# A change to a kernel

A Trainium2 kernel in raw Bass. Each change is traced through the code before it is run; then its result is given, and at the end why.

## The inputs

From the reference program:

~~~python
kernel_name = 'mk_adaln_d4_jaxref_r8_b0dc43'
~~~

The reference program's inputs, by name, type and shape:

~~~text
L0_attn_x: float32 [16, 256, 128]
L0_attn_w_qkv: float32 [128, 384]
L0_attn_w_out: float32 [128, 128]
L0_attn_bandha_gate: float32 [16, 8]
L0_ffn_gate_w: float32 [64, 128]
L0_ffn_gate_bias: float32 [64]
L0_ffn_w_gate: float32 [64, 128, 64]
L0_ffn_w_up: float32 [64, 128, 64]
L0_ffn_w_down: float32 [64, 64, 128]
L0_c: float32 [16, 128]
L0_wmod: float32 [128, 768]
L1_attn_Wq: float32 [128, 256]
L1_attn_Wk: float32 [128, 256]
L1_attn_Wv: float32 [128, 256]
L1_attn_Wo: float32 [256, 128]
L1_attn_lambda_q1: float32 [16, 8]
L1_attn_lambda_k1: float32 [16, 8]
L1_attn_lambda_q2: float32 [16, 8]
L1_attn_lambda_k2: float32 [16, 8]
L1_attn_rms_scale: float32 [16]
L1_ffn_Wfc_s: float32 [128, 512]
L1_ffn_bfc_s: float32 [512]
L1_ffn_Wproj_s: float32 [512, 128]
L1_ffn_bproj_s: float32 [128]
L1_ffn_Wr: float32 [128, 8]
L1_ffn_Wfc: float32 [8, 128, 512]
L1_ffn_bfc: float32 [8, 512]
L1_ffn_Wproj: float32 [8, 512, 128]
L1_ffn_bproj: float32 [8, 128]
L1_c: float32 [16, 128]
L1_wmod: float32 [128, 768]
L2_attn_Wq: float32 [128, 128]
L2_attn_bq: float32 [128]
L2_attn_Wk: float32 [8, 128]
L2_attn_Wv: float32 [8, 128]
L2_attn_bv: float32 [8]
L2_attn_Wo: float32 [128, 128]
L2_attn_bo: float32 [128]
L2_ffn_g1: float32 [128]
L2_ffn_g2: float32 [128]
L2_ffn_wq: float32 [128, 128]
L2_ffn_wk: float32 [128, 32]
L2_ffn_wv: float32 [128, 32]
L2_ffn_wo: float32 [128, 128]
L2_ffn_gate: float32 [128, 4]
L2_ffn_w1: float32 [4, 128, 384]
L2_ffn_w2: float32 [4, 384, 128]
L2_ffn_w3: float32 [4, 128, 384]
L2_c: float32 [16, 128]
L2_wmod: float32 [128, 768]
L3_attn_ln1_w: float32 [128]
L3_attn_ln1_b: float32 [128]
L3_attn_wq: float32 [128, 128]
L3_attn_bq: float32 [128]
L3_attn_wk: float32 [128, 128]
L3_attn_bk: float32 [128]
L3_attn_wv: float32 [128, 128]
L3_attn_bv: float32 [128]
L3_attn_wo: float32 [128, 128]
L3_attn_bo: float32 [128]
L3_attn_ln2_w: float32 [128]
L3_attn_ln2_b: float32 [128]
L3_attn_fc_w: float32 [128, 512]
L3_attn_fc_b: float32 [512]
L3_attn_proj_w: float32 [512, 128]
L3_attn_proj_b: float32 [128]
L3_ffn_w_router: float32 [8, 128]
L3_ffn_w1: float32 [8, 128, 176]
L3_ffn_w2: float32 [8, 176, 128]
L3_ffn_w3: float32 [8, 128, 176]
L3_c: float32 [16, 128]
L3_wmod: float32 [128, 768]
~~~

## The kernel

This version passes the check below. Parts that the changes do not touch are left out, as marked.

~~~python
from contextlib import ExitStack
import numpy as np
import concourse.bass as bass
from concourse import mybir
P = 128
F32 = mybir.dt.float32
BF16 = mybir.dt.bfloat16
ALU = mybir.AluOpType
ACT = mybir.ActivationFunctionType
AX = mybir.AxisListType.X
NB, T, D = 16, 256, 128
NTOK = NB * T
# ... lines 13 to 18 left out
C_ID, C_MEAN, C_TRI, C_COS, C_SIN = 0, 128, 256, 384, 640
# ... lines 20 to 37 left out
    up, lo = np.array([2.0 ** 36, 2.0 ** -17, 0.0]), np.array([0.0, -2.0 ** -16, -2.0 ** 37])
# ... lines 39 to 54 left out
        self.nc, self.ctx, self.ins = nc, ctx, ins
# ... lines 56 to 59 left out
        self.XT = self.sb("XT", [P, NTOK])
        self.HT = self.sb("HT", [P, NTOK])
        self.CST = self.sb("CST", [P, C_END])
        self.MOD = self.sb("MOD", [P, 4, 6, NB])
# ... lines 64 to 66 left out
        self.bank = [ctx.enter_context(nc.psum_tensor(f"bank{i}", [P, 512], F32)) for i in range(8)]
        self.ID = self.CST[:, C_ID:C_ID + P]
        self.MEAN = self.CST[:, C_MEAN:C_MEAN + P]
    def sb(self, name, shape, dt=F32, ctx=None):
        return (ctx or self.ctx).enter_context(self.nc.sbuf_tensor(name, shape, dt))
    def sem(self, name):
        if name not in self.sems:
            self.sems[name] = self.ctx.enter_context(self.nc.semaphore(name))
        return self.sems[name]
def start_phase(c, x_in):
    nc, b = c.nc, c.bank
    G = 4
# ... lines 79 to 85 left out
        XS = c.sb("XS", [P, NG, G, D], ctx=ctx)
# ... lines 87 to 89 left out
        x_turned, x_copied = c.sem("x_turned"), c.sem("x_copied")
        xv = x_in.rearrange("b (g p) d -> p (b g) d", p=P)
        block = ctx.enter_context(nc.Block())
        @block.sync
        def _(sp):
            sp.dma_start(c.CST[:, :], c.ins["consts"]).then_inc(const_in, 16)
            for g in range(NG):
                sp.dma_start(XS[:, g, :, :], xv[:, g * G:(g + 1) * G, :]).then_inc(x_landed[g], 16)
        @block.scalar
        def _(act):
            for l in range(4):
                act.dma_start(CT[:, l, :], c.ins[f"cT{l}"]).then_inc(mod_in, 16)
                act.dma_start(WM[:, l, :], c.ins[f"wmod{l}"]).then_inc(mod_in, 16)
            act.wait_ge(mod_in, 16 * 8)
            nc.scalar.activation(SC[:, :, :], CT[:, :, :], ACT.Silu).then_inc(silu_ready, 1)
        @block.gpsimd
        def _(pool):
            nc.gpsimd.memset(c.HALF[:, :], -0.5).then_inc(const_ready, 1)
            nc.gpsimd.memset(c.ONES[:, :], 1.0).then_inc(const_ready, 1)
        @block.tensor
        def _(pe):
            pe.wait_ge(const_in, 16)
            for g in range(NG):
                pe.wait_ge(x_landed[g], 16)
                if g >= 2:
                    pe.wait_ge(x_copied, g - 1)
                for k in range(G):
                    m = pe.transpose(b[g % 2][:, k * P:(k + 1) * P], XS[:, g, k, :], c.ID)
                m.then_inc(x_turned, 1)
            pe.wait_ge(silu_ready, 1)
            for l in range(4):
                for j in range(6):
                    m = pe.matmul(b[2][:, (l * 6 + j) * NB:(l * 6 + j + 1) * NB],
                                  WM[:, l, j * D:(j + 1) * D], SC[:, l, :], start=True, stop=True)
            m.then_inc(mod_mm, 1)
# ... lines 125 to 146 left out
    G = 4
# ... lines 148 to 150 left out
        XS = c.sb("XO", [P, NG, G, D], ctx=ctx)
        o_turned, o_copied, o_out = c.sem("o_turned"), c.sem("o_copied"), c.sem("o_out")
        block = ctx.enter_context(nc.Block())
        @block.tensor
        def _(pe):
            for g in range(NG):
                if g >= 2:
                    pe.wait_ge(o_copied, g - 1)
                for k in range(G):
                    t = g * G + k
                    m = pe.transpose(b[g % 2][:, k * P:(k + 1) * P], c.XT[:, t * P:(t + 1) * P], c.ID)
                m.then_inc(o_turned, 1)
        @block.vector
        def _(v):
            for g in range(NG):
                v.wait_ge(o_turned, g + 1)
                v.tensor_copy(XS[:, g, :, :].rearrange("p k d -> p (k d)"), b[g % 2][:, :]).then_inc(o_copied, 1)
        @block.sync
        def _(sp):
            for g in range(NG):
                sp.wait_ge(o_copied, g + 1)
                sp.dma_start(ov[:, g * G:(g + 1) * G, :], XS[:, g, :, :]).then_inc(o_out, 16)
            sp.wait_ge(o_out, 16 * NG)
class Signal:
    def __init__(self, sem):
        self.sem, self.base, self.per = sem, 0, 1
    def value(self, b, k=None):
        return b * self.per + (self.base + (self.per if k is None else k))
def after(eng, signal, b, k=None):
    value = signal.value(b, k)
    if not isinstance(value, int) or value > 0:
        eng.wait_ge(signal.sem, value)
def signals(c, **per):
    found = []
    for name, n in per.items():
        s = c.free.pop() if c.free else Signal(c.sem(name))
        s.per = n
        found.append(s)
    return found
def close(c, found, n=NB):
    for s in found:
        s.base += n * s.per
    c.free.extend(reversed(found))
def attention_phase(c, cfg):
    nc, bank = c.nc, c.bank
# ... lines 196 to 206 left out
    NS = NU // PK
    SV = HV if PK == 1 or HV == 16 else 2 * HV
    KROWS = P if causal else FREE
    R2 = cfg["CW"] // P
# ... lines 211 to 221 left out
        sb = lambda name, shape, dt=F32: c.sb(cfg["name"] + name, shape, dt, ctx)
# ... lines 223 to 255 left out
            LS, LE, NLAM = sb("LS", [P, 2, 16]), sb("LE", [P, 2, 16]), sb("NLAM", [P, 16])
            CSQ = sb("CSQ", [P, 2, 16, VW])
            CM, CR = sb("CM", [P, 2, 16]), sb("CR", [P, 2, 16])
        w_in, zeroed, vx_ones, sg_ready, sgm_ready, gate_mm, gate_ready, ls_ready, le_ready, lam_ready = (
            c.sem(cfg["name"][0:2] + n) if n in ("w_in", "zeroed", "vx_ones") else c.sem(n)
            for n in ("w_in", "zeroed", "vx_ones", "sg_ready", "sgm_ready", "gate_mm", "gate_ready",
                      "ls_ready", "le_ready", "lam_ready"))
        rows_in, rows_ready = c.sem(cfg["name"][0:2] + "rows_in"), c.sem(cfg["name"][0:2] + "rows_ready")
        S = signals(c, mean_ready=int(centered), xc_ready=int(centered), sq_ready=1, var_ready=1, ve_ready=1, rs_ready=1, dg_ready=1, bc_ready=1,
                    xn_ready=1, h_ready=1, qk_ready=QK, qk_copied=QK, half_ready=int(bool(rope)), rope_ready=int(bool(rope)),
                    hi_ready=R, res_ready=R, mid_ready=R, lo_ready=R, high_sent=32, mid_sent=32, parts_sent=16 * 10, high_sent_1=32 * (R - 1), mid_sent_1=32 * (R - 1), parts_sent_1=16 * 8 * (R - 1),
                    v_ready=1, v_copied=1, s_ready=NH, s_used=NH, nmq_ready=4 * int(causal), mt_ready=2, mhi_ready=2, mlo_ready=2, go=2,
                    st_ready=NH, p_ready=NH, pv_done=NU, ct_ready=NS, t_ready=NS, rc_ready=NS, cx_ready=NS,
                    dif_ready=2 * NS * DF, csq_ready=DF, cm_ready=2 * DF, cr_ready=DF, cxn_ready=DF,
# ... lines 270 to 296 left out
        tok = lambda b: slice(b * T, (b + 1) * T) if isinstance(b, int) else bass.ds(b * T, T)
        one = lambda b: slice(b, b + 1) if isinstance(b, int) else bass.ds(b, 1)
# ... lines 299 to 333 left out
        block = ctx.enter_context(nc.Block())
# ... lines 335 to 794 left out
def tok(b, n=T):
    return slice(b * n, (b + 1) * n) if isinstance(b, int) else bass.ds(b * n, n)
def one(b):
    return slice(b, b + 1) if isinstance(b, int) else bass.ds(b, 1)
def norm_phase(c, cfg, NT, LG=None, prefetch=()):
    nc, bank, SRC, centered = c.nc, c.bank, cfg["nsrc"], cfg["ncentered"]
    E = cfg.get("E", 0) if LG is not None else 0
    with ExitStack() as ctx:
        sb = lambda name, shape, dt=F32: c.sb(cfg["name"] + "n" + name, shape, dt, ctx)
# ... lines 804 to 807 left out
        S = signals(c, n_mean=int(centered), n_xc=int(centered), n_sq=1, n_var=1, n_ve=1, n_rs=1, n_dg=1, n_bc=1, n_xn=1,
                    n_h=1, n_copied=1, n_logits=int(E > 0), n_lg=int(E > 0))
        mean, xc, sq, var, ve, rs, dg, bc, xn, hr, copied, logits, lg = S
        w_in = c.sem(cfg["name"] + "n_w_in")
# ... lines 812 to 822 left out
        block = ctx.enter_context(nc.Block())
        @block.sync
        def _(sp):
            for dst, src in loads:
                sp.dma_start(dst, c.ins[src]).then_inc(w_in, 16)
            for dst, src, sem in prefetch:
                sp.dma_start(dst, c.ins[src]).then_inc(sem, 16)
# ... lines 830 to 868 left out
        def _(pool):
            def step(t, m):
                if has(-1, t):
                    d = (m - 1) % 2
                    after(pool, ve, t - 1)
                    after(pool, dg, t - 3)
                    nc.gpsimd.tensor_tensor(RS[:, d, :], VE[:, d, :], c.HALF[:, 0:2], ALU.pow).then_inc(rs.sem, 1)
            steps(pool, step)
        @block.scalar
        def _(act):
            def step(t, m):
                if has(0, t):
                    if centered:
                        after(act, xc, t)
                    after(act, var, t - 2)
                    nc.scalar.activation(SQ[:, m % 2, :], XC[:, m, :] if centered else SRC[:, tok(t)], ACT.Square).then_inc(sq.sem, 1)
                if has(-4, t):
                    after(act, hr, t - 4)
                    nc.scalar.copy(NT[:, tok(t - 4)], H[:, m % 4, :]).then_inc(copied.sem, 1)
            steps(act, step)
# ... lines 889 to 933 left out
NT_TILES = NTOK // P
def combine_phase(c, cfg, LG, CB3, CBF):
    nc, bank, E, name = c.nc, c.bank, cfg["E"], cfg["name"]
    N = NT_TILES
    G = 8
    with ExitStack() as ctx:
        sb = lambda nm, shape, dt=F32: c.sb(name + "c" + nm, shape, dt, ctx)
        PB, W = sb("PB", [P, N, E]), sb("W", [P, N, E])
        R1, R2, R3, R4 = (sb(f"R{k}", [P, N]) for k in range(4))
        GG = G if E == 64 else E
        KEY = sb("KEY", [P, N, GG])
        RK, SELG, CMP = sb("RK", [P, N, GG]), sb("SELG", [P, N, GG]), sb("CMP", [P, N, GG, GG])
# ... lines 946 to 949 left out
        if E == 64:
# ... lines 951 to 953 left out
            RUN = sb("RUN", [P, N, E])
# ... lines 955 to 958 left out
        block = ctx.enter_context(nc.Block())
        bc3 = lambda a, n: a.unsqueeze(2).to_broadcast([P, N, n])
        loads = [(BIAS[:, :], "rbias")] if E == 64 else []
        @block.sync
        def _(sp):
            for dst, src in loads:
                sp.dma_start(dst, c.ins[src]).then_inc(r_in, 16)
        @block.gpsimd
        def _(pool):
            nc.gpsimd.memset(CB3[:, :, :], 0.0).then_inc(r_z, 1)
# ... lines 969 to 1013 left out
        def _(v):
            count = [b0["step"]]
            def then(ins):
                count[0] += 1
                ins.then_inc(r_step, 1)
                v.wait_ge(r_step, count[0])
# ... lines 1020 to 1071 left out
            else:
# ... lines 1073 to 1079 left out
                if cfg["renorm"]:
# ... lines 1081 to 1083 left out
                    v.tensor_tensor(W[:, :, :], PB[:, :, :], bc3(R4[:, :], E), ALU.mult).then_inc(r_val, 1)
                else:
                    v.tensor_tensor(W[:, :, :], KEY[:, :, :], SELG[:, :, :], ALU.mult).then_inc(r_val, 1)
            c.counts["step"] = count[0]
            v.wait_ge(r_z, b0["z"] + 1)
            for k in range(NK + 1):
# ... lines 1090 to 1096 left out
                if k >= 1:
                    pl, t = piece(k - 1)
                    v.wait_ge(r_tm, b0["tm"] + k)
                    v.tensor_tensor(CB3[64:64 + EP, pl, t], TR[0:EP, k % 2, :], TM[0:EP, k % 2, :], ALU.subtract).then_inc(r_lo, 1)
# ... lines 1101 to 1104 left out
def experts_phase(c, cfg, NT, W1, W3, W2, CB3, CBF, w_in, nw):
    nc, bank, name = c.nc, c.bank, cfg["name"]
    NCH, sel, glu, fn = cfg["NCH"], cfg["sel"], cfg["glu"], cfg["fn"]
    F = 512
    NI = NTOK // F
    new = [s is not None and (m == 0 or sel[m - 1] != s) for m, s in enumerate(sel)]
    NBC = sum(new)
    kth = [sum(new[:m + 1]) - 1 for m in range(NCH)]
    gated = [s is not None for s in sel]
    NGT = sum(gated)
# ... lines 1115 to 1118 left out
    with ExitStack() as ctx:
        sb = lambda nm, shape, dt=F32: c.sb(name + "e" + nm, shape, dt, ctx)
        SG, HS, T1 = sb("SG", [P, 2, F]), sb("HS", [P, 4, F]), sb("T1", [P, F])
        SELB = sb("SELB", [P, max(NBC, 1), P], BF16)
        COL, FB, BPJ, TMP = sb("COL", [P, 1]), sb("FB", [P, NCH]), sb("BPJ", [8, P]), sb("TMP", [P, T])
# ... lines 1124 to 1129 left out
        S = signals(c, e_g=NCH, e_u=NCH * int(glu), e_act=NCH, e_bc=NBC, e_t1=NCH * int(glu), e_hs=NGT, e_dn=NCH,
# ... lines 1131 to 1137 left out
        def steps(eng, step):
            for i in range(2):
                step(i, i)
            with eng.Fori(0, (NI - 2) // 2) as k:
                for j in range(2):
                    step(k * 2 + (2 + j), j)
        block = ctx.enter_context(nc.Block())
        @block.sync
        def _(sp):
            for dst, src in small:
                sp.dma_start(dst, c.ins[src]).then_inc(s_in, 16)
        @block.gpsimd
# ... lines 1150 to 1155 stand in the diff
            pe.wait_ge(s_in, 16 * len(small))
            if NBC:
                pe.wait_ge(sel_in, 16)
            def up(i, j, m):
                q = (j * NCH + m) % 2
                x = NT[:, tok(i, F)]
                after(pe, act_done, i, m - 1)
                pe.matmul(bank[q][:, :], W1[:, m * P:(m + 1) * P], x, start=True, stop=True).then_inc(g_ready.sem, 1)
                if glu:
                    after(pe, t1_ready, i, m - 1)
# ... lines 1166 to 1175 left out
            def down(i, j, m):
# ... lines 1177 to 1184 left out
                if m == NCH - 1 and CBF is not None:
                    pe.matmul(bank[6 + j][:, :], BPJ[:, :], CBF[:, tok(i, F)], start=False, stop=True).then_inc(y_ready.sem, 1)
# ... lines 1187 to 1197 left out
        def _(act):
            act.wait_ge(s_in, 16 * len(small))
            def step(i, j):
                for m in range(NCH):
                    q = (j * NCH + m) % 2
                    after(act, g_ready, i, m + 1)
                    if glu:
                        after(act, t1_ready, i, m - 1)
                    elif gated[m]:
                        after(act, hs_ready, i - 1 if m == 0 else i, gi[(m - 1) % NCH])
                    if not gated[m]:
                        slot_used(act, i, m)
                    dst = HS[:, m % 4, :] if not gated[m] else SG[:, q, :]
                    nc.scalar.activation(dst, bank[q][:, :], fn, bias=FB[:, m:m + 1] if cfg.get("hbias") else 0.0)\
                        .then_inc(act_done.sem, 1)
            steps(act, step)
        @block.vector
        def _(v):
            v.wait_ge(s_in, 16 * len(small))
            def finish(i, j):
                after(v, y_ready if CBF is not None else dn_done, i)
                for n in range(2):
# ... lines 1220 to 1222 left out
                    if cfg.get("ybias") or cfg.get("plus"):
                        after(v, y_used, i, n)
                        if cfg.get("plus"):
                            v.scalar_tensor_tensor(TMP[:, :], y, COL[:, 0:1], c.HT[:, tok(b)], ALU.add, ALU.add).then_inc(y_tmp.sem, 1)
# ... lines 1227 to 1252 left out
def linear_attention_phase(c, NT):
    nc, bank = c.nc, c.bank
    N = NT_TILES
    with ExitStack() as ctx:
        sb = lambda nm, shape, dt=F32: c.sb("l" + nm, shape, dt, ctx)
        WQKV, BIAS, WO, BO = sb("WQKV", [P, 384]), sb("BIAS", [1, 384]), sb("WO", [P, P]), sb("BO", [P, 1])
        X, V, RL, EX, FQK = sb("X", [P, 2, P]), sb("V", [P, 2, P]), sb("RL", [P, 256]), sb("EX", [P, 256]), sb("F", [P, 2, 256])
# ... lines 1260 to 1262 left out
        w_in = c.sem("l_w_in")
        S = signals(c, l_x=1, l_p=1, l_v=1, l_rl=1, l_ex=1, l_f=1, l_m1=1, l_kv=1, l_ks=1, l_m2=1, l_num=1,
# ... lines 1265 to 1276 left out
        block = ctx.enter_context(nc.Block())
        @block.sync
        def _(sp):
            for dst, src in loads:
                sp.dma_start(dst, c.ins[src]).then_inc(w_in, 16)
# ... lines 1282 to 1321 left out
        def _(pool):
            def step(t, p):
                if has(1, t):
                    b, j = t + 1, 1 - p
                    fk = FQK[:, j, P:2 * P].rearrange("p (h d) -> p d h", d=8).unsqueeze(2).to_broadcast([P, 8, 8, 16])
                    vv = V[:, j, :].rearrange("p (h e) -> p e h", e=8).unsqueeze(1).to_broadcast([P, 8, 8, 16])
                    after(pool, vr, b)
                    after(pool, fr, b)
                    after(pool, kv, b - 2)
                    nc.gpsimd.tensor_tensor(M1[:, j, :, :, :], fk, vv, ALU.mult).then_inc(m1.sem, 1)
            steps(pool, step)
# ... lines 1333 to 1378 left out
def ffn(c, cfg):
    with ExitStack() as ctx:
        sb = lambda nm, shape, dt=F32: c.sb(cfg["name"] + nm, shape, dt, ctx)
        NCH, E = cfg["NCH"], cfg.get("E")
        NT = sb("NT", [P, NTOK])
        W1, W2 = sb("W1", [P, NCH * P]), sb("W2", [P, NCH, P])
        W3 = sb("W3", [P, NCH * P]) if cfg["glu"] else None
        w_in = c.sem(cfg["name"] + "w_in")
# ... lines 1387 to 1390 left out
        CBF = sb("CBF", [8, NTOK]) if cfg.get("ebias") else None
# ... lines 1392 to 1397 left out
def sparse_ffn(c, cfg):
    nc, bank = c.nc, c.bank
    E, N, CAP = 64, NT_TILES, cfg["CAP"]
    G, NQ, AHEAD = 8, 16, 8
    ROW, DUMMY = D + E, P
    NC4 = N // 4
    with ExitStack() as outer:
        ob = lambda nm, shape, dt=F32: c.sb("s" + nm, shape, dt, outer)
        W13, W2 = ob("W13", [P, E, P]), ob("W2", [P, E // 2, P])
        IDX = ob("IDX", [P, E], mybir.dt.int32)
        w_in = c.sem("s_w_in")
        XW = nc.dram_tensor("rows_and_weights", (DUMMY + NTOK, ROW), F32, kind="Internal").ap()
        ACC = [nc.dram_tensor(f"sums{a}", (DUMMY + NTOK, D), F32, kind="Internal").ap() for a in range(2)]
        token_rows = lambda a: a[DUMMY:DUMMY + NTOK, :].rearrange("(p n) d -> p n d", p=P)
        NT = c.HT
        with ExitStack() as ctx:
            sb = lambda nm, shape, dt=F32: c.sb("r" + nm, shape, dt, ctx)
            LG = sb("LG", [P, N, E])
            norm_phase(c, cfg, NT, LG, [(W13[:, :, :].rearrange("p e x -> p (e x)"), "w13_0", w_in),
                                        (W2[:, :, :].rearrange("p e x -> p (e x)"), cfg["w2"], w_in)])
            XTM, ZT = sb("XTM", [P, N, ROW]), sb("ZT", [P, D])
            PB, SFC, T1 = sb("PB", [P, N, E]), sb("SFC", [P, N, E]), sb("T1", [P, N, E])
            BIAS, M8 = sb("BIAS", [P, E]), sb("M8", [P, N, 8])
            M1, M2, CNT, GB, KEY, RK, SELG = (sb(nm, [P, N, 8]) for nm in ("M1", "M2", "CNT", "GB", "KEY", "RK", "SELG"))
            CMP = sb("CMP", [P, N, G, G])
            R1, R2 = sb("R1", [P, N]), sb("R2", [P, N])
            SEL, RUN = sb("SEL", [P, N, E], BF16), sb("RUN", [P, N, E], BF16)
            LOW, ONE = sb("LOW", [P, P], BF16), sb("ONE", [P, P], BF16)
# ... lines 1426 to 1429 left out
            TAB = sb("TAB", [P, 28])
# ... lines 1431 to 1459 left out
            def _(pool):
                nc.gpsimd.memset(ZT[:, :], 0.0).then_inc(zeroed.sem, 1)
                nc.gpsimd.memset(RUN[:, 0, :], 0.0).then_inc(zeroed.sem, 1)
                nc.gpsimd.memset(ONE[:, :], 1.0).then_inc(zeroed.sem, 1)
                nc.gpsimd.tensor_copy(LOW[:, :], c.CST[:, C_TRI:C_TRI + P]).then_inc(zeroed.sem, 1)
            @block.scalar
            def _(act):
                nc.scalar.activation(PB[:, :, :], LG[:, :, :], ACT.Sigmoid).then_inc(pb_ready.sem, 1)
                for g in range(8):
                    after(act, x_turned, 0, g + 1)
                    nc.scalar.copy(XTM[:, 4 * g:4 * g + 4, 0:D], bank[g % 2][:, :].rearrange("p (n d) -> p n d", n=4)).then_inc(x_copied.sem, 1)
# ... lines 1471 to 1501 left out
                def then(ins):
                    count[0] += 1
                    ins.then_inc(step_done.sem, 1)
                    after(v, step_done, 0, count[0])
# ... lines 1506 to 1590 left out
        with ExitStack() as ctx:
            sb = lambda nm, shape, dt=F32: c.sb("x" + nm, shape, dt, ctx)
            XG, XT4, SG, HM = sb("XG", [P, AHEAD, 4, ROW]), sb("XGT", [P, 2, 4, P]), sb("SG", [P, 2, 4, 64]), sb("HM", [P, 2, 4, 64])
            HTR, Y, LD = sb("HTR", [P, 2, 2, P]), sb("Y", [P, 4, 4, D]), sb("LD", [P, 2, N, D])
            LS = sb("LS", [P, 2, 4, D])
# ... lines 1596 to 1598 left out
            rows_in, added, sums_in = [c.sem(f"s_rows{k}") for k in range(AHEAD)], [c.sem(f"s_added{a}") for a in range(2)], S2[0:8]
# ... lines 1600 to 1602 left out
            def _(pool):
                def gather(e):
                    q = e // 4
                    nc.gpsimd.indirect_dma_start(XG[:, q % AHEAD, e % 4, :], None, XW[:, :], bass.IndirectOffsetOnAxis(IDX[:, e:e + 1], 0),
                                                 bounds_check=DUMMY + NTOK - 1, oob_is_err=True).then_inc(rows_in[q % AHEAD], 16)
                def scatter(e):
                    if e >= 2:
                        pool.wait_ge(added[e % 2], 16 * (e // 2))
                    nc.gpsimd.indirect_dma_start(ACC[e % 2][:, :], bass.IndirectOffsetOnAxis(IDX[:, e:e + 1], 0), Y[:, e // 4 % 4, e % 4, :], None,
                                                 bounds_check=DUMMY + NTOK - 1, oob_is_err=True, compute_op=ALU.add).then_inc(added[e % 2], 16)
# ... lines 1613 to 1621 left out
            def _(pe):
# ... lines 1623 to 1657 left out
                for g in range(8):
# ... lines 1659 to 1663 left out
                    mm.then_inc(sum_turned.sem, 1)
            @block.scalar
            def _(act):
                for t in range(NQ + 1):
                    q = t
                    if q < NQ:
                        after(act, turned, 0, q + 1)
                        if q >= 2:
                            after(act, up_done, 0, q - 1)
                        nc.scalar.copy(XT4[:, q % 2, :, :].rearrange("p k t -> p (k t)"), bank[q % 2][:, :]).then_inc(turned_copied.sem, 1)
                    q = t - 1
                    if q >= 0:
                        after(act, up_done, 0, q + 1)
                        if q >= 2:
                            after(act, h_done, 0, q - 1)
                        nc.scalar.activation(SG[:, q % 2, :, :], bank[2 + q % 2][:, :].rearrange("p (k x) -> p k x", k=4)[:, :, 0:64], ACT.Silu)\
                            .then_inc(silu_done.sem, 1)
            @block.vector
            def _(v):
                for t in range(NQ + 2):
                    q = t
                    if q < NQ:
                        after(v, silu_done, 0, q + 1)
                        v.wait_ge(rows_in[q % AHEAD], 64 * (q // AHEAD + 1))
                        if q >= 2:
                            after(v, h_turned, 0, q - 1)
                        for k in range(4):
                            made = v.scalar_tensor_tensor(HM[:, q % 2, k, :], SG[:, q % 2, k, :], XG[:, q % AHEAD, k, D + 4 * q + k:D + 4 * q + k + 1],
                                                          bank[2 + q % 2][:, k * P + 64:(k + 1) * P], ALU.mult, ALU.mult)
                        made.then_inc(h_done.sem, 1)
# ... lines 1694 to 1700 left out
                    if 0 <= q < NQ:
                        after(v, down_done, 0, q + 1)
                        if q >= 4:
                            for a in range(2):
                                v.wait_ge(added[a], 16 * 2 * (q - 3))
                        for h in range(2):
                            made = v.tensor_copy(Y[:, q % 4, h:4:2, :], bank[4 + 2 * (q % 2) + h][:, 0:2 * P].rearrange("p (k d) -> p k d", k=2))
                        made.then_inc(y_copied.sem, 1)
                l = cfg["layer"]
                def update(g):
                    after(v, sum_turned, 0, g + 1)
                    for n in range(2):
                        b = 2 * g + n
                        v.scalar_tensor_tensor(c.XT[:, tok(b)], bank[g % 2][:, n * T:(n + 1) * T], c.MOD[:, l, cfg["gmod"], one(b)], c.XT[:, tok(b)],
                                               ALU.mult, ALU.add).then_inc(x_updated.sem, 1)
                for g in range(8):
# ... lines 1717 to 1719 left out
                    v.tensor_tensor(LS[:, g % 2, :, :], LD[:, 0, 4 * g:4 * g + 4, :], LD[:, 1, 4 * g:4 * g + 4, :], ALU.add).then_inc(summed.sem, 1)
                    if g:
                        update(g - 1)
                update(7)
            @block.sync
            def _(sp):
                for a in range(2):
                    sp.wait_ge(added[a], 16 * E // 2)
                for g in range(8):
                    for a in range(2):
# ... lines 1730 to 1735 stand in the diff
        c = Chip(nc, ctx, ins)
        nc.disable_value_cache = True
        start_phase(c, ins["x"])
        ln = dict(centered=True, eps=1e-5)
        xnorm = dict(nsrc=c.XT, ncentered=True, neps=1e-5)
        hnorm = dict(nsrc=c.HT, ncentered=True, neps=1e-5)
        rms = dict(nsrc=c.HT, ncentered=False, neps=1.1920928955078125e-07)
        attention_phase(c, dict(ln, name="a0", score_slots=13, layer=0, NH=16, HK=16, HV=16, VW=8, CW=128, causal=True,
                                gate="gate0", wq="wq0", wk="wk0", wv="wv0", wo="wo0", src=c.XT, dst=c.XT))
# ... lines 1745 to 1753 stand in the diff
        attention_phase(c, dict(name="a4", score_slots=13, layer=2, centered=False, eps=rms["neps"], NH=16, HK=16, HV=4, VW=8, CW=128,
                                causal=True, rope=True, plain=True, gain="g1", wq="wq4", wk="wk4", wv="wv4", wo="wo4",
                                src=c.HT, dst=c.HT))
        ffn(c, dict(rms, name="f2", layer=2, gmod=5, ngain="g2", wr="wr2", E=4, renorm=True, NCH=12,
                    sel=[m // 3 for m in range(12)], glu=True, fn=ACT.Silu, w1="w1_2", w3="w3_2", w2="w2_2",
                    selector="sel2", plus=True))
        norm_phase(c, dict(xnorm, name="h3", layer=3, nmod=0), c.HT)
        with ExitStack() as part:
            NT = c.sb("NT3", [P, NTOK], F32, part)
            norm_phase(c, dict(hnorm, name="i3", ngain="ln1w", nshift="ln1b"), NT)
            linear_attention_phase(c, NT)
        ffn(c, dict(hnorm, name="f4", layer=3, gmod=2, ngain="ln2w", nshift="ln2b", NCH=4, sel=[None] * 4, glu=False,
                    fn=ACT.Gelu, w1="w1_4", w2="w2_4", hbias="hb4", ybias="yb4", plus=True))
        ffn(c, dict(xnorm, name="f3", layer=3, nmod=3, gmod=5, wr="wr3", E=8, renorm=False, NCH=11,
                    sel=list(range(11)), glu=True, fn=ACT.Silu, w1="w1_3", w3="w3_3", w2="w2_3", selector="sel3"))
        end_phase(c, out)
def layout(x):
# ... lines 1771 to 1803 left out
    i["wk4"] = f(np.concatenate([heads(wk, 16), heads(swap(wk), 16)], 1))
    i["wv4"], i["wo4"], i["g1"], i["g2"] = f(np.repeat(x["L2_ffn_wv"].reshape(D, 4, 1, HD), 2, axis=2).reshape(D, -1)), f(x["L2_ffn_wo"]), col(x["L2_ffn_g1"]), col(x["L2_ffn_g2"])
    i["wqkv3"] = f(np.concatenate([x[f"L3_attn_w{k}"] for k in "qkv"], 1))
    i["bqkv3"] = f(np.concatenate([x[f"L3_attn_b{k}"] for k in "qkv"]).reshape(1, -1))
    i["wo3"], i["bo3"] = f(x["L3_attn_wo"]), col(x["L3_attn_bo"])
    for n in ("ln1", "ln2"):
        i[n + "w"], i[n + "b"] = col(x[f"L3_attn_{n}_w"]), col(x[f"L3_attn_{n}_b"])
    up = lambda w: f(w.transpose(1, 0, 2).reshape(D, -1))
    down = lambda w: f(w.reshape(-1, P, D).transpose(1, 0, 2).reshape(P, -1))
    chunks = lambda b: f(b.reshape(-1, P).T)
# ... lines 1814 to 1828 stand in the diff
    w, a, e = r // 64, r // 8 % 8, r % 8
    for k in range(8):
        s[:, k], s[:, 8 + k], s[:, 16 + k] = e == k, a == k, (e == k) * np.where(w, 1.0, 32.0)
    s[:, 24], s[:, 25], s[:, 26] = r + 1, r, 96 - r
    return s
def selector(E, width, n):
    s = np.zeros((P, n, P), np.float32)
    for m in range(n):
        for p in range(P):
            s[(m * P + p) // width % 32:P:32, m, p] = 1.0
    return s.reshape(P, -1)
def kernel(**inputs):
# ... lines 1841 to 1844 left out
    ins = {n: nc.dram_tensor(f"in_{n}", a.shape, mybir.dt.from_np(a.dtype), kind="ExternalInput").ap()
# ... lines 1846 to 1850 left out
~~~

## The check

Each version is built for the chip and then run in the instruction-level simulator with its race detector on. The run must end, and the outputs must be finite and agree with the reference within bounds. A version can fail by a data race, a semaphore race, a deadlock, NaN or inf, wrong values, a read of memory that it has not written, or a refusal by the build. The simulator fills memory that was never written with NaN and refuses most reads of bytes that still belong to an earlier tile.

## Change 1, to the kernel above

~~~diff
--- before.py
+++ after.py
@@ -1150,6 +1150,13 @@
         def _(pool):
             if NBC:
                 nc.gpsimd.dma_start(SELB[:, :, :].rearrange("p k x -> p (k x)"), c.ins[cfg["selector"]]).then_inc(sel_in, 16)
+            if cfg.get("rows"):
+                rows, slot, place, rows_out = cfg["rows"]
+                for n in range(NT_TILES):
+                    for k in range(2):
+                        nc.gpsimd.indirect_dma_start(place[:, :], bass.IndirectOffsetOnAxis(slot[:, k, n:n + 1], 0), rows[:, k, n, :], None,
+                                                     bounds_check=place.shape[0] - 1, oob_is_err=True).then_inc(rows_out, 16)
+                pool.wait_ge(rows_out, 16 * 2 * NT_TILES)
         @block.tensor
         def _(pe):
             pe.wait_ge(w_in, 16 * nw)
@@ -1730,6 +1737,293 @@
                         sp.dma_start(LD[:, a, 4 * g:4 * g + 4, :], token_rows(ACC[a])[:, 4 * g:4 * g + 4, :]).then_inc(sums_in[g].sem, 16)
     close(c, S, 1)
     close(c, S2, 1)
+def routed_ffn(c, cfg):
+    nc, bank = c.nc, c.bank
+    E, N, G, TILE = 8, NT_TILES, 8, 2 * P
+    TILES = 2 * NTOK // TILE + E
+    ROW, DUMMY, RING = D + 2, P, 8
+    NCH = 36
+    l = cfg["layer"]
+    NT = c.HT
+    I32 = mybir.dt.int32
+    with ExitStack() as outer:
+        ob = lambda nm, shape, dt=F32: c.sb("g" + nm, shape, dt, outer)
+        W1, W2 = ob("W1", [P, 4 * P]), ob("W2", [P, NCH, P])
+        w_in, rows_out = c.sem("g_w_in"), c.sem("g_rows_out")
+        CBF, XTM = ob("CBF", [8, NTOK]), ob("XTM", [P, 2, N, ROW])
+        SLOT, EXPERT, TAB = ob("SLOT", [P, 2, N], I32), ob("EXPERT", [P, TILES], I32), ob("TAB", [P, N + TILES + 1])
+        WALL = c.ins[cfg["w1"]]
+        XS = nc.dram_tensor("rows_by_slot", (TILES * TILE, ROW), F32, kind="Internal").ap()
+        ACC = [nc.dram_tensor(f"routed{a}", (DUMMY + NTOK, D), F32, kind="Internal").ap() for a in range(2)]
+        token_rows = lambda a: a[DUMMY:DUMMY + NTOK, :].rearrange("(p n) d -> p n d", p=P)
+        with ExitStack() as ctx:
+            sb = lambda nm, shape, dt=F32: c.sb("u" + nm, shape, dt, ctx)
+            LG = sb("LG", [P, N, E])
+            norm_phase(c, cfg, NT, LG, [(W1[:, :], "w1_1s", w_in), (W2[:, :, :].rearrange("p m d -> p (m d)"), cfg["w2"], w_in)])
+            ZB = sb("ZB", [P, 2112])
+            PB, KEY, W = sb("PB", [P, N, E]), sb("KEY", [P, N, E]), sb("W", [P, N, E])
+            RK, SELG, CMP = sb("RK", [P, N, E]), sb("SELG", [P, N, E]), sb("CMP", [P, N, E, E])
+            SEL, LOW, ONE = sb("SEL", [P, N, E], BF16), sb("LOW", [P, P], BF16), sb("ONE", [P, P], BF16)
+            SUM = sb("SUM", [P, 2, N, E])
+            CUM = sb("CUM", [P, 2, E])
+            NI, NS, NF, BASE = sb("NI", [P, E], I32), sb("NS", [P, E], I32), sb("NF", [P, E]), sb("BASE", [P, E])
+            R1, R2 = sb("R1", [P, N]), sb("R2", [P, N])
+            RP = sb("RP", [P, 2, N])
+            TE = sb("TE", [P, TILES, E])
+            TF = sb("TF", [P, TILES])
+            S = signals(c, g_tab=16, g_zeroed=3, g_zero_out=16 * 9, g_shifted=1, g_exp=1, g_turned=8, g_copied=8, g_sel=1, g_pos=1, g_w=1,
+                        g_w_turned=8, g_w_copied=8, g_step=0)
+            (tab_in, zeroed, zero_out, shifted, exp_done, x_turned, x_copied, sel_ready, pos_ready, w_ready, w_turned, w_copied,
+             step_done) = S
+            bc3 = lambda a: a.unsqueeze(2).to_broadcast([P, N, E])
+            bcn = lambda a: a.unsqueeze(1).to_broadcast([P, N, E])
+            flat = lambda a: a.rearrange("p n e -> p (n e)")
+            block = ctx.enter_context(nc.Block())
+            @block.sync
+            def _(sp):
+                sp.dma_start(TAB[:, :], c.ins["tiles8"]).then_inc(tab_in.sem, 16)
+                after(sp, zeroed, 0, 1)
+                rows = XS.rearrange("(p n) d -> p (n d)", p=P)
+                for k in range(5):
+                    sp.dma_start(rows[:, 2080 * k:2080 * k + 2080], ZB[:, 0:2080]).then_inc(zero_out.sem, 16)
+                for a in range(2):
+                    rows = ACC[a].rearrange("(p n) d -> p (n d)", p=P)
+                    for k in range(2):
+                        sp.dma_start(rows[:, 2112 * k:2112 * k + 2112], ZB[:, :]).then_inc(zero_out.sem, 16)
+                after(sp, zero_out, 0, 16 * 9)
+            @block.gpsimd
+            def _(pool):
+                nc.gpsimd.memset(ZB[:, :], 0.0).then_inc(zeroed.sem, 1)
+                nc.gpsimd.memset(ONE[:, :], 1.0).then_inc(zeroed.sem, 1)
+                nc.gpsimd.tensor_copy(LOW[:, :], c.CST[:, C_TRI:C_TRI + P]).then_inc(zeroed.sem, 1)
+            @block.scalar
+            def _(act):
+                after(act, shifted, 0, 1)
+                nc.scalar.activation(PB[:, :, :], PB[:, :, :], ACT.Exp).then_inc(exp_done.sem, 1)
+                for g in range(8):
+                    after(act, x_turned, 0, g + 1)
+                    rows = bank[g % 2][:, :].rearrange("p (n d) -> p n d", n=4)
+                    nc.scalar.copy(XTM[:, 0, 4 * g:4 * g + 4, 0:D], rows)
+                    nc.scalar.copy(XTM[:, 1, 4 * g:4 * g + 4, 0:D], rows).then_inc(x_copied.sem, 1)
+                for g in range(8):
+                    after(act, w_turned, 0, g + 1)
+                    nc.scalar.copy(CBF[0:E, tok(g, 512)], bank[2 + g % 2][0:E, :]).then_inc(w_copied.sem, 1)
+            @block.tensor
+            def _(pe):
+                for g in range(8):
+                    if g >= 2:
+                        after(pe, x_copied, 0, g - 1)
+                    for k in range(4):
+                        t = 4 * g + k
+                        mm = pe.transpose(bank[g % 2][:, k * P:(k + 1) * P], NT[:, t * P:(t + 1) * P], c.ID)
+                    mm.then_inc(x_turned.sem, 1)
+                after(pe, zeroed, 0, 3)
+                after(pe, sel_ready, 0, 1)
+                pe.matmul(bank[4][:, 0:N * E], LOW[:, :], flat(SEL[:, :, :]), start=True, stop=True)
+                pe.matmul(bank[5][:, 0:N * E], ONE[:, :], flat(SEL[:, :, :]), start=True, stop=True).then_inc(pos_ready.sem, 1)
+                after(pe, w_ready, 0, 1)
+                for g in range(8):
+                    if g >= 2:
+                        after(pe, w_copied, 0, g - 1)
+                    for n in range(4):
+                        mm = pe.transpose(bank[2 + g % 2][0:E, n * P:(n + 1) * P], W[:, 4 * g + n, :], c.ID)
+                    mm.then_inc(w_turned.sem, 1)
+            @block.vector
+            def _(v):
+                count = [0]
+                def then(ins):
+                    count[0] += 1
+                    ins.then_inc(step_done.sem, 1)
+                    after(v, step_done, 0, count[0])
+                then(v.tensor_reduce(R1[:, :], LG[:, :, :], AX, ALU.max))
+                v.tensor_tensor(PB[:, :, :], LG[:, :, :], bc3(R1[:, :]), ALU.subtract).then_inc(shifted.sem, 1)
+                after(v, exp_done, 0, 1)
+                then(v.tensor_reduce(R1[:, :], PB[:, :, :], AX, ALU.add))
+                then(v.reciprocal(R2[:, :], R1[:, :]))
+                then(v.tensor_tensor(KEY[:, :, :], PB[:, :, :], bc3(R2[:, :]), ALU.mult))
+                for a in range(E):
+                    if a:
+                        v.tensor_tensor(CMP[:, :, a, 0:a], KEY[:, :, 0:a], KEY[:, :, a:a + 1].to_broadcast([P, N, a]), ALU.is_ge)
+                    made = v.tensor_tensor(CMP[:, :, a, a:E], KEY[:, :, a:E], KEY[:, :, a:a + 1].to_broadcast([P, N, E - a]), ALU.is_gt)
+                then(made)
+                then(v.tensor_reduce(RK[:, :, :], CMP[:, :, :, :], AX, ALU.add))
+                v.tensor_scalar(SEL[:, :, :], RK[:, :, :], 1.5, None, ALU.is_lt).then_inc(sel_ready.sem, 1)
+                then(v.tensor_scalar(SELG[:, :, :], RK[:, :, :], 1.5, None, ALU.is_lt))
+                then(v.tensor_tensor(PB[:, :, :], KEY[:, :, :], SELG[:, :, :], ALU.mult))
+                then(v.tensor_reduce(R1[:, :], PB[:, :, :], AX, ALU.add))
+                then(v.reciprocal(R2[:, :], R1[:, :]))
+                made = v.tensor_tensor(W[:, :, :], PB[:, :, :], bc3(R2[:, :]), ALU.mult)
+                made.then_inc(w_ready.sem, 1)
+                after(v, pos_ready, 0, 1)
+                then(v.tensor_copy(SUM[:, 0, :, :], bank[5][:, 0:N * E].rearrange("p (n e) -> p n e", e=E)))
+                for r in range(5):
+                    k, a, b = 1 << r, r % 2, 1 - r % 2
+                    v.tensor_copy(SUM[:, b, 0:k, :], SUM[:, a, 0:k, :])
+                    then(v.tensor_tensor(SUM[:, b, k:N, :], SUM[:, a, k:N, :], SUM[:, a, 0:N - k, :], ALU.add))
+                then(v.tensor_scalar(NI[:, :], SUM[:, 1, N - 1, :], TILE - 1.0, None, ALU.add))
+                then(v.tensor_scalar(NS[:, :], NI[:, :], 8, None, ALU.arith_shift_right))
+                then(v.tensor_copy(CUM[:, 0, :], NS[:, :]))
+                then(v.tensor_copy(NF[:, :], NS[:, :]))
+                for r in range(3):
+                    k, a, b = 1 << r, r % 2, 1 - r % 2
+                    v.tensor_copy(CUM[:, b, 0:k], CUM[:, a, 0:k])
+                    then(v.tensor_tensor(CUM[:, b, k:E], CUM[:, a, k:E], CUM[:, a, 0:E - k], ALU.add))
+                then(v.tensor_tensor(BASE[:, :], CUM[:, 1, :], NF[:, :], ALU.subtract))
+                then(v.tensor_scalar(BASE[:, :], BASE[:, :], float(TILE), 1.0, ALU.mult, ALU.add))
+                then(v.tensor_tensor(SUM[:, 1, :, :], SUM[:, 1, :, :], bcn(BASE[:, :]), ALU.add))
+                then(v.tensor_tensor(SUM[:, 1, :, :], SUM[:, 1, :, :], bank[5][:, 0:N * E].rearrange("p (n e) -> p n e", e=E), ALU.subtract))
+                then(v.tensor_tensor(SUM[:, 1, :, :], SUM[:, 1, :, :], bank[4][:, 0:N * E].rearrange("p (n e) -> p n e", e=E), ALU.add))
+                then(v.tensor_tensor(SUM[:, 0, :, :], SUM[:, 1, :, :], SELG[:, :, :], ALU.mult))
+                then(v.tensor_reduce(RP[:, 0, :], SUM[:, 0, :, :], AX, ALU.max))
+                then(v.tensor_reduce(R1[:, :], SUM[:, 0, :, :], AX, ALU.add))
+                then(v.tensor_tensor(RP[:, 1, :], R1[:, :], RP[:, 0, :], ALU.subtract))
+                then(v.tensor_scalar(SLOT[:, :, :], RP[:, :, :], -1.0, None, ALU.add))
+                after(v, tab_in, 0, 16)
+                for k in range(2):
+                    then(v.tensor_tensor(KEY[:, :, :], SUM[:, 0, :, :], bc3(RP[:, k, :]), ALU.is_equal))
+                    then(v.tensor_tensor(KEY[:, :, :], KEY[:, :, :], W[:, :, :], ALU.mult))
+                    v.tensor_copy(XTM[:, k, :, D], TAB[:, 0:N])
+                    then(v.tensor_reduce(XTM[:, k, :, D + 1], KEY[:, :, :], AX, ALU.add))
+                then(v.tensor_tensor(TE[:, :, :], TAB[:, N:N + TILES].unsqueeze(2).to_broadcast([P, TILES, E]),
+                                     CUM[:, 1, :].unsqueeze(1).to_broadcast([P, TILES, E]), ALU.is_ge))
+                then(v.tensor_reduce(TF[:, :], TE[:, :, :], AX, ALU.add))
+                then(v.tensor_scalar(EXPERT[:, :], TF[:, :], E - 1.0, None, ALU.min))
+                after(v, w_copied, 0, 8)
+                after(v, x_copied, 0, 8)
+                step_done.per = count[0]
+        close(c, S, 1)
+        experts_phase(c, dict(cfg, name="f1", NCH=4, sel=[None] * 4, glu=False, hbias="hb1s", rows=(XTM, SLOT, XS, rows_out)),
+                      NT, W1, None, W2[:, 32:36, :], None, CBF, w_in, 2)
+        with ExitStack() as ctx:
+            sb = lambda nm, shape, dt=F32: c.sb("y" + nm, shape, dt, ctx)
+            XG, XT2, HS = sb("XG", [P, RING, 2, ROW]), sb("XT", [P, 2, TILE]), sb("HS", [P, 2, 4, TILE])
+            Y, ID2, FB = sb("Y", [P, 4, 2, D]), sb("ID", [P, 4, 2], I32), sb("FB", [P, 32])
+            WT = sb("WT", [P, 4, 4 * P])
+            LD, LS = sb("LD", [P, 2, N, D]), sb("LS", [P, 2, 4, D])
+            S2 = signals(c, **{f"s_sums{g}": 32 for g in range(8)}, **{f"y_rows{g}": 16 * TILES // RING for g in range(RING)},
+                         **{f"y_weights{g}": 4 * TILES for g in range(4)}, y_b_in=16, y_turned=TILES, y_t_copied=TILES, y_up=2 * TILES,
+                         y_h=2 * TILES, y_down=TILES, y_y=TILES, s_summed=8, s_sum_turned=8, s_x=16)
+            sums_in, rows_in, weights_in = S2[0:8], S2[8:8 + RING], S2[8 + RING:12 + RING]
+            b_in, turned, turned_copied, up_done, h_done, down_done, y_copied, summed, sum_turned, x_updated = S2[12 + RING:]
+            added, ADDED0 = [c.sem(f"s_added{a}") for a in range(2)], 16 * 32
+            block = ctx.enter_context(nc.Block())
+            @block.sync
+            def _(sp):
+                sp.dma_start(FB[:, :], c.ins["hb1r"]).then_inc(b_in.sem, 16)
+                for j in range(TILES):
+                    expert = sp.value_load(EXPERT[0:1, j:j + 1], min_val=0, max_val=E - 1)
+                    if j >= 4:
+                        after(sp, up_done, 0, 2 * j - 6)
+                    sp.dma_start(WT[:, j % 4, :], WALL[:, bass.ds(expert * 512, 512)]).then_inc(weights_in[j % 4].sem, 16)
+                    if j >= RING:
+                        after(sp, y_copied, 0, j - RING + 1)
+                    sp.dma_start(XG[:, j % RING, :, :], XS[j * TILE:(j + 1) * TILE, :].rearrange("(p s) d -> p s d", p=P))\
+                        .then_inc(rows_in[j % RING].sem, 16)
+                for a in range(2):
+                    sp.wait_ge(added[a], ADDED0 + 16 * TILES)
+                for g in range(8):
+                    for a in range(2):
+                        sp.dma_start(LD[:, a, 4 * g:4 * g + 4, :], token_rows(ACC[a])[:, 4 * g:4 * g + 4, :]).then_inc(sums_in[g].sem, 16)
+            @block.gpsimd
+            def _(pool):
+                for j in range(TILES):
+                    after(pool, y_copied, 0, j + 1)
+                    for a in range(2):
+                        if j:
+                            pool.wait_ge(added[a], ADDED0 + 16 * j)
+                        nc.gpsimd.indirect_dma_start(ACC[a][:, :], bass.IndirectOffsetOnAxis(ID2[:, j % 4, a:a + 1], 0), Y[:, j % 4, a, :], None,
+                                                     bounds_check=DUMMY + NTOK - 1, oob_is_err=True, compute_op=ALU.add).then_inc(added[a], 16)
+            @block.tensor
+            def _(pe):
+                for t in range(TILES + 2):
+                    j = t - 1
+                    if 0 <= j < TILES:
+                        after(pe, weights_in[j % 4], 0, 16 * (j // 4 + 1))
+                        after(pe, turned_copied, 0, j + 1)
+                        for m in range(4):
+                            if m % 2 == 0 and j >= 2:
+                                after(pe, h_done, 0, 2 * j - 3 + m // 2)
+                            mm = pe.matmul(bank[2 + j % 2 * 2 + m // 2][:, m % 2 * TILE:(m % 2 + 1) * TILE],
+                                           WT[:, j % 4, m * P:(m + 1) * P], XT2[:, j % 2, :], start=True, stop=True)
+                            if m % 2:
+                                mm.then_inc(up_done.sem, 1)
+                    j = t
+                    if j < TILES:
+                        after(pe, rows_in[j % RING], 0, 16 * (j // RING + 1))
+                        if j >= 2:
+                            after(pe, turned_copied, 0, j - 1)
+                        for s in range(2):
+                            mm = pe.transpose(bank[j % 2][:, s * P:(s + 1) * P], XG[:, j % RING, s, 0:D], c.ID)
+                        mm.then_inc(turned.sem, 1)
+                    j = t - 2
+                    if 0 <= j:
+                        expert = pe.value_load(EXPERT[0:1, j:j + 1], min_val=0, max_val=E - 1)
+                        after(pe, h_done, 0, 2 * j + 2)
+                        if j >= 2:
+                            after(pe, y_copied, 0, j - 1)
+                        for s in range(2):
+                            for m in range(4):
+                                w2 = W2[:, bass.ds(expert * 4 + m, 1), :].rearrange("p m d -> p (m d)")
+                                mm = pe.matmul(bank[6 + j % 2][:, s * P:(s + 1) * P], HS[:, j % 2, m, s * P:(s + 1) * P], w2,
+                                               start=(m == 0), stop=(m == 3))
+                        mm.then_inc(down_done.sem, 1)
+                for g in range(8):
+                    after(pe, summed, 0, g + 1)
+                    if g >= 2:
+                        after(pe, x_updated, 0, 2 * (g - 1))
+                    for k in range(4):
+                        mm = pe.transpose(bank[g % 2][:, k * P:(k + 1) * P], LS[:, g % 2, k, :], c.ID)
+                    mm.then_inc(sum_turned.sem, 1)
+            @block.scalar
+            def _(act):
+                after(act, b_in, 0, 16)
+                for j in range(TILES):
+                    expert = act.value_load(EXPERT[0:1, j:j + 1], min_val=0, max_val=E - 1)
+                    if j >= 2:
+                        after(act, down_done, 0, j - 1)
+                    for m in range(4):
+                        if m % 2 == 0:
+                            after(act, up_done, 0, 2 * j + 1 + m // 2)
+                        made = nc.scalar.activation(HS[:, j % 2, m, :], bank[2 + j % 2 * 2 + m // 2][:, m % 2 * TILE:(m % 2 + 1) * TILE],
+                                                    ACT.Gelu_apprx_tanh, bias=FB[:, bass.ds(expert * 4 + m, 1)])
+                        if m % 2:
+                            made.then_inc(h_done.sem, 1)
+            @block.vector
+            def _(v):
+                for t in range(TILES + 2):
+                    j = t
+                    if j < TILES:
+                        after(v, turned, 0, j + 1)
+                        if j >= 2:
+                            after(v, up_done, 0, 2 * j - 2)
+                        v.tensor_copy(XT2[:, j % 2, :], bank[j % 2][:, 0:TILE]).then_inc(turned_copied.sem, 1)
+                    j = t - 2
+                    if 0 <= j:
+                        after(v, down_done, 0, j + 1)
+                        after(v, rows_in[j % RING], 0, 16 * (j // RING + 1))
+                        if j >= 4:
+                            for a in range(2):
+                                v.wait_ge(added[a], ADDED0 + 16 * (j - 3))
+                        v.tensor_scalar(ID2[:, j % 4, :], XG[:, j % RING, :, D], TAB[:, N + TILES:N + TILES + 1], None, ALU.max)
+                        for s in range(2):
+                            made = v.tensor_scalar(Y[:, j % 4, s, :], bank[6 + j % 2][:, s * P:(s + 1) * P], XG[:, j % RING, s, D + 1:D + 2], None,
+                                                   ALU.mult)
+                        made.then_inc(y_copied.sem, 1)
+                def update(g):
+                    after(v, sum_turned, 0, g + 1)
+                    for n in range(2):
+                        b = 2 * g + n
+                        v.scalar_tensor_tensor(c.XT[:, tok(b)], bank[g % 2][:, n * T:(n + 1) * T], c.MOD[:, l, cfg["gmod"], one(b)], c.XT[:, tok(b)],
+                                               ALU.mult, ALU.add).then_inc(x_updated.sem, 1)
+                for g in range(8):
+                    after(v, sums_in[g], 0, 32)
+                    if g >= 2:
+                        after(v, sum_turned, 0, g - 1)
+                    v.tensor_tensor(LS[:, g % 2, :, :], LD[:, 0, 4 * g:4 * g + 4, :], LD[:, 1, 4 * g:4 * g + 4, :], ALU.add).then_inc(summed.sem, 1)
+                    if g:
+                        update(g - 1)
+                update(7)
+        close(c, S2, 1)
 _OUT = (NB, T, D)
 def build(nc, ins, out):
     with ExitStack() as ctx:
@@ -1745,9 +2039,8 @@
         sparse_ffn(c, dict(xnorm, name="f0", layer=0, nmod=3, gmod=5, wr="wr0", E=64, CAP=128, w2="w2_0"))
         attention_phase(c, dict(ln, name="a1", score_slots=28, layer=1, NH=32, HK=32, HV=16, VW=16, CW=256, causal=True, diff=True,
                                 cscale="cscale", wq="wq1", wk="wk1", wv="wv1", wo="wo1", src=c.XT, dst=c.XT))
-        ffn(c, dict(xnorm, name="f1", layer=1, nmod=3, gmod=5, wr="wr1", E=8, renorm=True, NCH=36,
-                    sel=[m // 4 for m in range(32)] + [None] * 4, glu=False, fn=ACT.Gelu_apprx_tanh,
-                    w1="w1_1", w2="w2_1", selector="sel1", hbias="hb1", ybias="yb1", ebias="eb1"))
+        routed_ffn(c, dict(xnorm, name="f1", layer=1, nmod=3, gmod=5, wr="wr1", E=8, fn=ACT.Gelu_apprx_tanh,
+                           w1="w1_1", w2="w2_1", ybias="yb1", ebias="eb1"))
         attention_phase(c, dict(ln, name="a2", score_slots=13, layer=2, NH=16, HK=1, HV=1, VW=8, CW=128, causal=False,
                                 bq="bq2", bv="bv2", bo="bo2", wq="wq2", wk="wk2", wv="wv2", wo="wo2", src=c.XT, dst=c.XT))
         norm_phase(c, dict(xnorm, name="h2", layer=2, nmod=3), c.HT)
@@ -1814,15 +2107,17 @@
     i["w13_0"], i["w2_0"] = up(np.concatenate([x["L0_ffn_w_gate"], x["L0_ffn_w_up"]], 2)), down(x["L0_ffn_w_down"])
     i["slots"], i["tiles"] = slot_tables(), bits16(np.broadcast_to(np.repeat(np.arange(NT_TILES), 64), (P, NT_TILES * 64)))
     i["wr0"], i["rbias"] = f(x["L0_ffn_gate_w"].T), f(np.broadcast_to(x["L0_ffn_gate_bias"], (P, 64)))
-    i["w1_1"] = f(np.concatenate([up(x["L1_ffn_Wfc"]), x["L1_ffn_Wfc_s"]], 1))
+    i["w1_1"], i["w1_1s"] = up(x["L1_ffn_Wfc"]), f(x["L1_ffn_Wfc_s"])
     i["w2_1"] = f(np.concatenate([down(x["L1_ffn_Wproj"]), down(x["L1_ffn_Wproj_s"])], 1))
-    i["hb1"] = f(np.concatenate([chunks(x["L1_ffn_bfc"]), chunks(x["L1_ffn_bfc_s"])], 1))
+    i["hb1r"], i["hb1s"] = chunks(x["L1_ffn_bfc"]), chunks(x["L1_ffn_bfc_s"])
+    p = np.arange(P, dtype=np.float32)[:, None]
+    i["tiles8"] = f(np.concatenate([P + p * NT_TILES + np.arange(NT_TILES)[None, :], np.broadcast_to(np.arange(40)[None, :], (P, 40)), p], 1).astype(np.float32))
     i["wr1"], i["yb1"], i["eb1"] = f(x["L1_ffn_Wr"]), col(x["L1_ffn_bproj_s"]), f(x["L1_ffn_bproj"])
     i["w1_2"], i["w3_2"], i["w2_2"], i["wr2"] = up(x["L2_ffn_w1"]), up(x["L2_ffn_w3"]), down(x["L2_ffn_w2"]), f(x["L2_ffn_gate"])
     i["w1_3"], i["w3_3"], i["w2_3"], i["wr3"] = up(x["L3_ffn_w1"]), up(x["L3_ffn_w3"]), down(x["L3_ffn_w2"]), f(x["L3_ffn_w_router"].T)
     i["w1_4"], i["w2_4"] = f(x["L3_attn_fc_w"]), down(x["L3_attn_proj_w"])
     i["hb4"], i["yb4"] = chunks(x["L3_attn_fc_b"]), col(x["L3_attn_proj_b"])
-    i["sel1"], i["sel2"], i["sel3"] = selector(8, 128, 8), selector(4, 128, 4), selector(8, 176, 11)
+    i["sel2"], i["sel3"] = selector(4, 128, 4), selector(8, 176, 11)
     return i
 def slot_tables():
     s, r = np.zeros((P, 28), np.float32), np.arange(P)
~~~

### Trace

1. The diff, in order.
- `experts_phase`, gpsimd block: 64 indirect scatters of `rows[:, k, n, :]` into `place`, counted on `rows_out`.
- New `routed_ffn`: `norm_phase` into `c.HT`; a routing block (banks 0-5, `XTM`, `SLOT`, `EXPERT`, `CBF`, zeroing of `XS` and `ACC`); `experts_phase` for the shared 4 chunks; a 40-tile block (banks 0-7, rings `XG`, `WT`, `XT2`, `HS`, `Y`, `ID2`).
- `build`: `ffn` f1 replaced by `routed_ffn`.
- `layout`: `w1_1` split, `hb1r`/`hb1s`, new `tiles8`; `sel1` removed.

2. Sizes. TILES = 2·4096/256 + 8 = 40. `XS` is 10240 rows × 130; per partition 10400 = 5·2080. `ACC` is 4224 rows × 128; per partition 4224 = 2·2112. `zero_out` gets 9·16 = 144, as declared. `TAB` has 32+40+1 = 73 columns, and `tiles8` is built as 32, 40 and 1. The sync block waits for all nine zeroing DMAs, so no row is left unwritten.

3. Space in the widest new stage: `XT`+`HT` 32 KiB; outer `W1` 2, `W2` 18, `CBF` 16 and `XTM` 32.5 KiB; last block `XG` 8.1, `XT` 2, `HS` 8, `Y` 4, `WT` 8, `LD` 32 and `LS` 4 KiB. About 167 KiB plus constants, against about 208 KiB usable. The margin is large.

4. Does routing give each token its own slot? The prefix loop r = 0..4 ends with b = 1 (shift 16), so `SUM[:,1]` holds the inclusive chunk sum; subtracting bank 5 makes it exclusive. `CUM` after r = 2 is in half 1. `BASE` = 256·(CUM−count)+1, and bank 4 adds the within-chunk position. `SLOT` subtracts 1, so slots start at the expert's base if `C_TRI` is strict. The constants are left out. The +1 makes every selected value positive; it fits a strict triangle. `RP[:,1]` = sum − max is exact below 2^24. The sum of ceil(count/256) never exceeds 40. No overflow of `XS`.

5. Same-engine reads. Each dependent vector step passes through `then`, which waits on `step_done`. The copies `SUM[:, b, 0:k]` and `CUM[:, b, 0:k]` precede a disjoint write that is waited for. `W` has only `w_ready`, but many waited later vector instructions stand before its vector read. `step_done.per = count[0]` is set before `close`. `PB` goes vector, `shifted`, scalar, `exp_done`, vector. The pieces of `XTM` are disjoint: scalar writes 0:128, vector writes 128 and 129. Only one input of each `SUM` operation is PSUM.

6. Operands. `NI` and `NS` are int32, so the shift by 8 acts on integer data, consistent with the Trainium skill's "DVE: scalar operands, raw-bit mode", where a logical or arithmetic shift operates on bits. Matmul operands `LOW`, `ONE`, `SEL` are all BF16 holding 0 or 1. Gpsimd touches no PSUM. These instructions are admissible as printed.

7. PE and ACT in the routing block. Transposes for g ≥ 2 wait `x_copied` g−1, which means group g−2 copied. Weight transposes use banks 2 and 3 with the same rule. Bank 4 and 5 matmuls end before `pos_ready`. `CBF` is written on 0:8 for all 8 groups before the block closes. No bank is shared in time.

8. Shared experts. `NCH=4`, all `sel` None, so NBC = 0; no selector is loaded. `W2[:, 32:36, :]` indexes m = 0..3. `w_in` is new and gets two loads, matching `nw` = 2. `FB` is [P,4] and `hb1s` is 4 chunks. The final matmul with `BPJ` and `CBF` still adds routed biases. The `small` list is left out; the old f1 also supplied `ebias` and `ybias`.

9. The 64 scatters. Could two name the same row? Step 4 gives distinct slots over both choices and all tokens, and these are plain writes. The DMA page of the Trainium skill forbids a repeated index within one DMA and orders nothing between DMAs; distinct rows need no order. `pool.wait_ge(rows_out, 1024)` equals 64·16, so no partial count is used. Whether a detector judges the rows or the whole `place` AP is not shown; that stays a risk.

10. Token ids. Chunk n, partition p is token 128n+p; its id is 128 + 32p + n. `token_rows` places that row at [p, n], and the final transposes put it back at columns 128n+p. An unused slot has id 0; `ALU.max` with p gives dummy row p. Within one scatter every index is distinct.

11. Loads in the tile block. `WT`, j = 4 waits `up_done` 2, tile 0's two increments; j = 20 waits 34, tile 16; j = 39 waits 72, tile 35. `XG`, j = 8 waits `y_copied` 1; j = 39 waits 32, tile 31. `weights_in` reaches 160 = 4·40, `rows_in` 80. Each next load is issued after the consumers' waits, so no partial count of a later DMA mixes in.

12. Compute. Up tile j waits `h_done` 2j−3 and 2j−2: tile j−2's halves in the same banks. `XT2` for j waits `up_done` 2j−2, tile j−2. ACT waits `down_done` j−1, tile j−2, before rewriting `HS`. Down waits `y_copied` j−1. Tile 0: up needs `turned_copied` 1, from the transpose at t = 0; down at t = 2 needs `h_done` 2. Tile 39: up at t = 40, down at t = 41 with `h_done` 80. Vector at t = 41 waits `down_done` 40. No cycle. Down groups in one bank run one after the other, s = 0 before s = 1, so clearing bits harms no open group.

13. Accumulation. Does reused `s_added` carry the right base? `sparse_ffn` issues 32 scatters per `a`: 512 = `ADDED0`. Scatter j waits 512+16j, so read-modify-writes on each `ACC[a]` are serial, as the DMA page demands. Vector at j = 4 waits 528, tile 0 landed, before reusing `Y` and `ID2`; at j = 39, 1088. Sync waits 1152 before `LD`. Closed by the numbers.

14. Dynamic values. `value_load` reads `EXPERT` written in an earlier block, clamped to 0..7. `expert * 512` ends at 4096, the width of `w1_1`; `expert * 4 + m` stays below 32 in `FB` and `W2`. There are 40 loads each on SP, PE and ACT, unrolled; how registers are returned is not printed, so build pressure stays open.

15. Tail. PE for g ≥ 2 waits `x_updated` 2(g−1); vector waits `sum_turned` g−1 before reusing `LS`. The x update counts 16, as declared. Banks 0 and 1 were drained by `turned_copied` 40 before tile 39's up.

16. Weighing: no printed line gives a fault. The riskiest new access is the set of unordered scatters into `XS`, closed by the distinct slots and the wait for 1024; second is the register use of the unrolled loads. The forecast is a pass.

Verdict before the run: it passes the check (chance of passing: 69 in 100).

### Result

The version passed the check.

## Why change 1 passed

A near version read memory that it had not written, or went out of bounds:

~~~text
RuntimeError: Attempt to read data for sbuf tensor gXTM (id: 145) accessed memory that's potentially conflicting with
  - a1QH (line 71, 
~~~

From that version to this one (the hunks that bear on the fault; 5 others are left out):

~~~diff
--- before.py
+++ after.py
@@ -1742,5 +1742,5 @@
     E, N, G, TILE = 8, NT_TILES, 8, 2 * P
     TILES = 2 * NTOK // TILE + E
-    ROW, DUMMY, RING = D + 4, P, 8
+    ROW, DUMMY, RING = D + 2, P, 8
     NCH = 36
     l = cfg["layer"]
@@ -1786,5 +1786,5 @@
                 rows = XS.rearrange("(p n) d -> p (n d)", p=P)
                 for k in range(5):
-                    sp.dma_start(rows[:, 2112 * k:2112 * k + 2112], ZB[:, :]).then_inc(zero_out.sem, 16)
+                    sp.dma_start(rows[:, 2080 * k:2080 * k + 2080], ZB[:, 0:2080]).then_inc(zero_out.sem, 16)
                 for a in range(2):
                     rows = ACC[a].rearrange("(p n) d -> p (n d)", p=P)
~~~

The easiest place to break was the row width of `XTM`. `rows[:, k, n, :]` makes the scatter read every column of a row, so every column needs a writer first.

With `ROW` at `D + 2` there are 130 columns. The scalar engine writes `0:D` in both halves for all 32 chunks. The vector engine writes column `D` with `v.tensor_copy(XTM[:, k, :, D], TAB[:, 0:N])` and column `D + 1` with the reduce of `KEY`. All of this stands in the block before `experts_phase`.

The near version had `ROW` at `D + 4`, 132 columns, and the printed code has no writer for 130 and 131. Its message names `gXTM` and, as the memory's other holder, `a1QH`, a tensor of attention a1. The reader is likely the scatter in `experts_phase`; the message as printed does not name it.

The zeroing follows the width: 10240·130/128 = 10400 = 5·2080, where the near version needed 10560 = 5·2112. The deciding rule is the checker's, stated with the check: it refuses most reads of bytes that still belong to an earlier tile. The message shows it applied.

The trace in hindsight. The forecast was right. Step 5 decided it, with "scalar writes 0:128, vector writes 128 and 129"; with the 130 of step 2 this covers the row. The trace never drew that conclusion, and step 16 ranked slot collisions and registers higher.

Loose as a citation: step 6, "a logical or arithmetic shift operates on bits": the raw-bit section lists only logical shifts. Step 13, "Scatter j waits 512+16j": scatter 0 has no `added` wait (`if j:`); the sync wait for 512 in `sparse_ffn` came earlier.

Steps 4 and 8 rested on left-out constants and `small`. The pass settles, for this checker, the doubt over unordered scatters in step 9 and register pressure in the build in step 14. A chip run is not run.

To carry over. When a DMA sends whole rows of a tile assembled in pieces by several engines, add up the written columns against the row width and look for padding columns that nobody fills.
